# A change to a kernel

A Trainium2 kernel in raw Bass. Each change is traced through the code before it is run; then its result is given, and at the end why.

## The inputs

From the reference program:

~~~python
kernel_name = 'mk_conv_attn_hybrid_d2_conv_nchw128_r2_04ec46'
~~~

The reference program's inputs, by name, type and shape:

~~~text
x: float32 [8, 64, 32, 32]
L0_conv_offset_w: float32 [18, 64, 3, 3]
L0_conv_offset_b: float32 [18]
L0_conv_weight: float32 [64, 64, 3, 3]
L0_conv_bias: float32 [64]
L1_attn_w_q: float32 [1024, 64]
L1_attn_w_k: float32 [1024, 64]
L1_attn_w_v: float32 [1024, 64]
L1_attn_w_o: float32 [64, 1024]
L1_ffn_sigma: float32 [16]
L1_ffn_phi: float32 [2048, 16]
L1_ffn_M_u: float32 [4, 3, 64, 64]
L1_ffn_M_phi_plus: float32 [4, 16, 64, 64]
L1_ffn_M_phi_minus: float32 [4, 16, 64, 64]
L1_ffn_log_weights: float32 [4]
L1_ffn_gumbel: float32 [4]
~~~

## The kernel

This version passes the check below. Parts that the changes do not touch are left out, as marked.

~~~python
from contextlib import ExitStack
import numpy as np
import concourse.bass as bass
from concourse import mybir
F32 = mybir.dt.float32
BF16 = mybir.dt.bfloat16
F32R = mybir.dt.float32r
I32 = mybir.dt.int32
ALU = mybir.AluOpType
ACT = mybir.ActivationFunctionType
AX = mybir.AxisListType
P = 128
B, C, H, W = 8, 64, 32, 32
S = H * W
G = B // 2
NT = S // P
# ... lines 17 to 19 left out
NCH = -(-PIX // P)
# ... lines 21 to 25 left out
HB = 512
MASKED = -1.0e30
# ... lines 28 to 37 left out
def wait_apart(eng, sem, value, apart):
    eng.wait_ge(sem, value)
    eng.sem_inc(apart, 1)
def open_memory(nc, ctx, stage):
    def sb(name, shape, dt=F32):
        return ctx.enter_context(nc.sbuf_tensor(f"{stage}_{name}", shape, dt))
# ... lines 44 to 48 left out
def offsets_stage(nc, m, d):
    with ExitStack() as ctx:
        sb, ps, sem = open_memory(nc, ctx, "offsets")
# ... lines 52 to 64 left out
        offS = sb("offS", [36, S])
# ... lines 66 to 78 left out
        s_const = sem("const")
        s_w = sem("w")
        s_zero = sem("zero")
        s_dve = sem("dve")
        s_apart = sem("apart")
# ... lines 84 to 97 left out
        with nc.Block() as block:
            @block.vector
            def _(dve):
                dve.memset(xpad[:, :, :], 0.0).then_inc(s_zero, 1)
                dve.memset(offw[:, :, :], 0.0).then_inc(s_zero, 1)
                dve.memset(zrow[:, :], 0.0).then_inc(s_zero, 1)
# ... lines 104 to 108 left out
        with nc.Block() as block:
            @block.sync
            def _(sp):
                for g in range(G):
                    sp.dma_start(m.X[:, g, :], d.x[2 * g:2 * g + 2].rearrange("b c h w -> (b c) (h w)")).then_inc(s_x, 16)
                sp.dma_start(pair_avg[:, :], d.pair_avg).then_inc(s_const, 16)
# ... lines 115 to 117 left out
                sp.dma_start(base[:, :, :, :], d.base).then_inc(s_const, 16)
                sp.dma_start(rowbase[:, :], d.rowbase).then_inc(s_const, 16)
                sp.dma_start(m.ident[:, :], d.ident).then_inc(s_const, 16)
                sp.wait_ge(s_zero, 3)
                for corner in range(4):
                    shift = HP * (corner // 2) + corner % 2
                    for n, first in ((FRONT - shift, 0), (shift, FRONT - shift + B * PIX)):
                        if n:
                            sp.dma_start(d.table[first:first + n, corner, :], zrow[0:n, :]).then_inc(s_ends, 16)
# ... lines 127 to 142 left out
                sp.wait_ge(s_const, 64)
            @block.vector
            def _(dve):
                do = Chain(dve, s_dve)
                dve.wait_ge(s_x, 16 * G)
                for g in range(G):
                    for h in range(2):
                        ins = dve.bn_stats(stats[:, g, h, :], m.X[:, g, h * HB:(h + 1) * HB])
# ... lines 151 to 160 left out
                do(dve.tensor_tensor(var[:, :], mv[:, :, 1], dev[:, :], ALU.add))
                dve.sem_inc(s_sq, 1)
                dve.wait_ge(s_avg, 2)
                do(dve.tensor_scalar(var[:, :], psA[:, G:2 * G], GN_EPS, None, ALU.add))
# ... lines 165 to 167 left out
                dve.wait_ge(s_const, 64)
                N = 11
                with dve.Fori(0, G) as g:
                    step = Chain(dve, s_dve, g * N + do.n)
                    dve.wait_ge(s_pixps, 3 * g + 3)
                    dve.tensor_scalar(xpad[:, 1:H + 1, 1:W + 1], m.X[:, g, :].rearrange("p (h w) -> p h w", h=H),
# ... lines 174 to 176 left out
                    step(dve.tensor_tensor(at[:, :, :, :, :].rearrange("p t b k y -> p (t b k y)"),
                                           psT[:, 0:NT * 36],
                                           base[:, :, :, :].rearrange("p t b o -> p (t b o)"), ALU.add))
# ... lines 180 to 189 left out
                    step(dve.tensor_scalar(near_, far_, -1.0, 1.0, ALU.mult, ALU.add))
# ... lines 191 to 197 left out
                    step(dve.scalar_tensor_tensor(
                        out=idxf[:, g, :, :, :].rearrange("p t b k -> p (t b k)"),
                        in0=fl[:, :, :, :, 0].rearrange("p t b k -> p (t b k)"), scalar=float(HP),
                        in1=fl[:, :, :, :, 1].rearrange("p t b k -> p (t b k)"), op0=ALU.mult, op1=ALU.add))
# ... lines 202 to 204 left out
                do(dve.tensor_tensor(flat, flat, rowbase[:, :], ALU.add))
                do(dve.tensor_copy(m.IDX[:, :, :, :].rearrange("p n b k -> p (n b k)"), flat))
            @block.tensor
            def _(pe):
                pe.wait_ge(s_const, 64)
# ... lines 210 to 214 left out
                with pe.Fori(0, G) as g:
# ... lines 216 to 234 left out
                    wait_apart(pe, s_offread, g + 1, s_apart)
# ... lines 236 to 239 left out
            def _(act):
# ... lines 241 to 243 left out
                with act.Fori(0, G) as g:
# ... lines 245 to 248 left out
                    for k, w, n in ((0, 4, P), (1, 4, P), (2, 1, P), (2, 1, PIX - (NCH - 1) * P)):
# ... lines 250 to 253 left out
                        first = 4 * k if n == P else NCH - 1
                        ins = act.activation(pixT[0:n, first:first + w, :].rearrange("p a b -> p (a b)"),
                                             psP[0:n, k, (first % 4) * P:(first % 4 + w) * P], ACT.Copy)
                        if k < 2 or n < P:
                            ins.then_inc(s_pixT, 1)
def deform_stage(nc, m, d):
    with ExitStack() as ctx:
        sb, ps, sem = open_memory(nc, ctx, "deform")
# ... lines 262 to 296 left out
        s_apart = sem("apart")
# ... lines 298 to 315 left out
        with nc.Block() as block:
# ... lines 317 to 335 left out
            def _(pool):
                with pool.Fori(0, G * NT) as it:
                    for r in range(2):
                        wait_apart(pool, s_gfree[r], it + 1, s_apart)
                        pool.tensor_copy(idx[:, r, :], m.IDX[:, it, r, :]).then_inc(s_idx, 1)
                        wait_apart(pool, s_idx, 2 * it + r + 1, s_apart)
# ... lines 342 to 347 left out
            def _(dve):
# ... lines 349 to 353 left out
                with dve.Fori(0, G) as g:
                    with dve.Fori(0, NT) as t:
                        for r in range(2):
# ... lines 357 to 362 left out
                            step(dve.tensor_tensor(half[:, :, :, :].rearrange("p k q c -> p k (q c)"),
                                                   gat[:, r, :, 0:2, :].rearrange("p k q c -> p k (q c)"),
                                                   gat[:, r, :, 2:4, :].rearrange("p k q c -> p k (q c)"), ALU.add))
                            dve.sem_inc(s_gfree[r], 1)
                            dve.wait_ge(s_smpT, 2 * it + r + 1)
                            dve.tensor_tensor(smp[:, r, :].rearrange("p (k c) -> p k c", k=K2), half[:, :, 0, :],
                                              half[:, :, 1, :], ALU.add).then_inc(s_smp, 1)
# ... lines 370 to 375 left out
                        dve.sem_inc(s_apart, 1)
# ... lines 377 to 379 left out
                        step(dve.tensor_scalar(var[:, :], mv[:, :, 1], LN_EPS, None, ALU.add))
# ... lines 381 to 391 left out
            def _(pe):
                pe.wait_ge(s_w, 48)
                with pe.Fori(0, G * NT) as it:
# ... lines 395 to 411 left out
                    wait_apart(pe, s_xn, it + 1, s_apart)
# ... lines 413 to 416 left out
            def _(act):
                with act.Fori(0, G) as g:
                    with act.Fori(0, NT) as t:
                        it = g * NT + t
                        act.wait_ge(s_res, 2 * it + 2)
                        act.activation(xs[:, :], m.X[:, g, bass.ds(t * P, P)], ACT.Copy).then_inc(s_xs, 1)
# ... lines 423 to 431 left out
                            act.activation(m.T[:, g * 2 + (r + 1), t, :], psR[:, r, 0:C], ACT.Copy).then_inc(s_out, 1)
                        act.wait_ge(s_var, it + 1)
                        act.activation(std[:, :], var[:, :], ACT.Sqrt).then_inc(s_std, 1)
                        act.wait_ge(s_xnT, it + 1)
                        act.wait_ge(s_st, 16 * it + 16)
                        act.activation(xT[0:C, :, :], psX[0:C, :, :], ACT.Copy).then_inc(s_xh, 1)
STEPS = [(0,), (3,), (1,), (2,), (4, 5), (7, 6)]
NS = len(STEPS)
UNITS = {
    0: [[("rope", 0), ("max", 7)], [("max", 6), ("rope", 1)], [("rope", 2), ("max", 5, 1)], [("max", 4, 0), ("rope", 3)],
        [("max", 3, 2), ("v", 0)], [("row",), ("out",), ("v", 1)]],
    1: [[("max", 7)], [("max", 6)], [("max", 5)], [("max", 4, 0), ("max", 2)], [("max", 3, 1)], [("row",), ("out",)]],
}
LAST_MAX = [[u for units in UNITS[h] for u in units if u[0] == "max"][-1] for h in range(2)]
FIRST_MAX = [[u for units in UNITS[h] for u in units if u[0] == "max"][0] for h in range(2)]
BODY_HEADS = 4
UPPER_AT = {1: 0, 2: 1, 3: 2, 4: 3}
SLOTS = 3
PV_LAG = 2
PV_AT = {(0, "end"): -2, (1, "before"): -1, (2, "end"): 0, (3, "end"): 1, (4, "end"): 2, (5, "end"): 3}
LEAVE_AT = 1
ORDER = [(h, j, u) for h in range(BODY_HEADS) for j in range(NS) for u in [("S", j)] + UNITS[h % 2][j]]
AHEAD = [(2, NS - 1, ("rope", r)) for r in range(4)] + [(2, NS - 1, ("v", 0)), (2, NS - 1, ("v", 1))] + \
        [(3, NS - 1, u) for units in UNITS[1] for u in units if u[0] in ("max", "row")]
N_BODY, N_AHEAD = len(ORDER), len(AHEAD)
assert N_BODY % SLOTS == 0
BY_ACT = ("S", "row")
def reads_before(units, n, by_act):
    return sum((u[0] in BY_ACT) == by_act for _, _, u in units[:n])
ACT_AHEAD, DVE_AHEAD = reads_before(AHEAD, N_AHEAD, True), reads_before(AHEAD, N_AHEAD, False)
ACT_BODY, DVE_BODY = reads_before(ORDER, N_BODY, True), reads_before(ORDER, N_BODY, False)
def columns(step):
    tiles = STEPS[step]
    if len(tiles) == 1:
        width = S - P * tiles[0]
        lead = HB - width // 2 if width > HB else 0
        return lead, [(tiles[0], P * tiles[0], lead, lead + width)]
    if tiles[0] > tiles[1]:
        return P, [(tiles[0], S - 2 * P, 0, 2 * P), (tiles[1], P * tiles[1], 2 * P, 2 * P + S - P * tiles[1])]
    first = S - P * tiles[0]
    return 0, [(tiles[0], P * tiles[0], 0, first), (tiles[1], P * tiles[1], first, first + S - P * tiles[1])]
def by_bank(first, end):
    return [(max(first, c), min(end, c + HB)) for c in range(0, S, HB) if max(first, c) < min(end, c + HB)]
def widths(step):
    return sum(S - P * j for j in STEPS[step])
def places(kind):
    return [i for i, (_, _, u) in enumerate(ORDER) if u[0] == kind]
def attention_stage(nc, m, d):
    NIT = B * HEADS // BODY_HEADS
    CB = HEADS // BODY_HEADS
    poff, pstep, ptot = {}, [], 0
    for tiles in STEPS:
        if tiles[0] % 4 == 3:
            ptot += P
        pstep.append(ptot)
        for j in tiles:
            poff[j] = ptot
            ptot += S - P * j
    with ExitStack() as ctx:
        sb, ps, sem = open_memory(nc, ctx, "attention")
        xb = sb("xb", [P, 2, S], F32R)
        wt = sb("wt", [P, 2, 2, 5, P], F32R)
        wo = sb("wo", [E + 1, HEADS, E + 1])
        cosT = sb("cosT", [P, S])
        sinT = sb("sinT", [P, S])
        KA = sb("KA", [P, 4, S], F32R)
        QA = sb("QA", [P, 4, S], F32R)
        KB = sb("KB", [P, 4, S], F32R)
        QB = sb("QB", [P, 4, S], F32R)
        tA = sb("tA", [P, 2, HB])
        tB = sb("tB", [P, 2, HB])
        qk = sb("qk", [P, 2, HB])
        probs = sb("probs", [P, 2, S])
        probs_h = sb("probs_h", [P, ptot], F32R)
        probs_l = sb("probs_l", [P, ptot], F32R)
        Vh = sb("Vh", [P, 2, NT, 2, E + 1], F32R)
        Vl = sb("Vl", [P, 2, NT, 2, E], F32R)
        yT = sb("yT", [E + 1, 2, S])
        scaled = sb("scaled", [P, NT, C])
        mx = sb("mx", [P, 2, NT])
# ... lines 512 to 519 stand in the diff
        s_init = sem("init")
        s_zero = sem("zero")
        s_ones = sem("ones")
        s_apart = sem("apart")
        s_in = [sem("in0"), sem("in1")]
        s_full = sem("full")
        s_act = sem("act")
        s_dve = sem("dve")
        s_hi = sem("hi")
        s_pv = sem("pv")
        s_lo = sem("lo")
        s_sum = sem("sum")
        s_H = sem("H")
        s_dup = sem("dup")
        s_L = sem("L")
        s_low = sem("low")
        s_rec = sem("rec")
        s_mx = sem("mx")
        s_y = sem("y")
        with nc.Block() as block:
            @block.sync
            def _(sp):
                sp.wait_ge(s_init, 4)
                for h in range(2):
# ... lines 544 to 551 stand in the diff
                pool.memset(Vl[:, :, :, :, :].bitcast(F32), 0.0).then_inc(s_init, 1)
                pool.memset(wo[:, :, :], 0.0).then_inc(s_init, 1)
                pool.wait_ge(s_init, 3)
                pool.memset(wo[E:E + 1, :, E:E + 1], 1.0).then_inc(s_init, 1)
                pool.wait_ge(s_init, 4)
                pool.memset(probs_l[:, :].bitcast(F32), 0.0).then_inc(s_ones, 1)
                pool.memset(probs_h[:, :].bitcast(F32), 1.0).then_inc(s_ones, 1)
                pool.wait_ge(s_ones, 2)
                for j in (3, 7):
                    pool.memset(probs_h[:, poff[j] - P:poff[j]].bitcast(F32), 0.0).then_inc(s_ones, 1)
            @block.vector
            def _(dve):
                for t in (QB, KB):
                    dve.memset(t[E:P, 0:4:2, :].bitcast(F32), 0.0)
                    dve.memset(t[0:E, 1:4:2, :].bitcast(F32), 0.0).then_inc(s_zero, 1)
                dve.wait_ge(s_zero, 2)
# ... lines 568 to 575 stand in the diff
        def v_columns(slot):
            return pss[:, slot, :].rearrange("p (t b a e) -> p t b a e", t=4, b=2, a=2)[:, :, 1, :, :]
        with nc.Block() as block:
            @block.sync
            def _(sp):
                def load(r, image, pair):
                    sp.dma_start(xb[:, r, :].bitcast(F32), d.xn[image]).then_inc(s_in[r], 16)
                    sp.dma_start(wt[:, r, :, :, :].rearrange("p s a n -> p (s a n)").bitcast(F32),
                                 d.wsplit[pair].rearrange("p s n -> p (s n)")).then_inc(s_in[r], 16)
                def copy(pp, w, done):
                    sp.wait_ge(s_H, done)
                    for n in range(2):
                        rows, others = slice(E * n, E * n + E), slice(E * (1 - n), E * (1 - n) + E)
                        src = (KA, QA)[w][rows, 2 * pp + n, :]
                        dst = KB[rows, 2 * pp + n, :] if w == 0 else QA[others, 2 * pp + n, :]
                        sp.dma_start(dst.bitcast(F32), src.bitcast(F32)).then_inc(s_dup, 16)
                load(0, 0, 0)
                load(1, 0, 1)
                for w in range(2):
                    copy(0, w, 2 * w + 4)
                sp.wait_ge(s_full, 6)
                load(0, 0, 2)
                v1, v0 = [i for i, (_, _, u) in enumerate(ORDER) if u == ("v", 1)]
                with sp.Fori(0, B) as b:
                    with sp.Fori(0, CB) as c:
                        it = b * CB + c
                        for pp, last_v in ((1, v1), (0, v0)):
                            for w in range(2):
                                copy(pp, w, 8 * it + (4 * (2 - pp) + 2 * w + 4))
                            sp.wait_ge(s_full, it * N_BODY + (N_AHEAD + last_v + 1))
                            cc = c + (2 - pp)
                            load(pp, (b + cc // CB) % B, (cc % CB) * 2 + pp)
                sp.wait_ge(s_in[0], 32 * NIT + 64)
                sp.wait_ge(s_in[1], 32 * NIT + 32)
                sp.wait_ge(s_dup, 64 * (2 * NIT + 1))
            @block.tensor
            def _(pe):
                def unit(h, u, slot, it, head=None):
                    kind = u[0]
                    out = pss[:, slot, :]
                    nh = (h + 1) % BODY_HEADS
                    pp = 1 - h // 2
                    if kind == "S":
                        j = u[1]
                        if j == 0:
                            pe.wait_ge(s_L, 4 * (2 * it + h // 2) + 4)
                            pe.wait_ge(s_act, it * ACT_BODY + (ACT_AHEAD + ROW_READ[h]))
                        for kt_, q0, c0, c1 in columns(j)[1]:
                            for a, (kt, qt) in enumerate(((KA, QA), (KB, QB))):
                                for p0, p1 in by_bank(c0, c1):
# ... lines 626 to 632 stand in the diff
                            pe.wait_ge(s_dup, 64 * (2 * it + (h + 1) // 2) + 64)
                            pe.wait_ge(s_L, 4 * (2 * it + (h + 1) // 2) + 2)
                        first = 0
                        for i in u[1:]:
# ... lines 637 to 647 stand in the diff
                            ins = pe.matmul(out[0:2, i * P:(i + 1) * P], mx_b[:, nh % 2, i, :], identb[:, :],
                                            start=True, stop=True)
                    elif kind == "rope":
                        w, c = divmod(u[1], 2)
                        if u[1] == 0:
                            pe.wait_ge(s_in[pp], 32 * (it + 1 + h // 2))
                        for a in range(2):
                            for part in range(2):
                                ins = pe.matmul(out[:, a * HB:(a + 1) * HB], wt[:, pp, part, 2 * (1 - w) + a, :],
                                                xb[:, pp, c * HB:(c + 1) * HB], start=(part == 0), stop=(part == 1))
                    elif kind == "v":
                        for t in range(4):
                            tok = (4 * u[1] + t) * P
                            for part in range(2):
                                ins = pe.matmul(out[:, 2 * t * P:2 * (t + 1) * P], xb[:, pp, tok:tok + P],
                                                wt[:, pp, part, 3:5, :].rearrange("p a n -> p (a n)"),
                                                start=(part == 0), stop=(part == 1))
                    elif kind == "out":
                        project(out, (h - 1) % 2, BODY_HEADS * it + h + 1, head)
                        return
                    ins.then_inc(s_full, 1)
                def project(out, buffer, count, head):
                    pe.wait_ge(s_y, count)
                    for t in range(NT):
                        ins = pe.matmul(out[:, t * P:t * P + E + 1], yT[:, buffer, t * P:(t + 1) * P], wo[:, head, :],
                                        start=True, stop=True)
                    ins.then_inc(s_full, 1)
                keys = [kt_ for tiles in STEPS for kt_ in tiles]
                last_key = [kt_ for kt_ in keys if kt_ < 4][-1], keys[-1]
                def pv(it, h, j):
                    pe.wait_ge(s_lo, BODY_HEADS * NS * it + NS * h + j + 3 + NS)
                    if j == 0 and (h >= 0):
                        pe.wait_ge(s_y, BODY_HEADS * it + h + 1)
                    for kt_ in STEPS[j]:
                        q = poff[kt_] - P * kt_
                        for a, (v, cols, pr) in enumerate(((Vh, E + 1, probs_h), (Vl, E, probs_h), (Vh, E + 1, probs_l))):
                            for c0, c1 in by_bank(P * kt_, S):
                                c0 = min(c0, c1 - 2 * P)
                                ins = pe.matmul(psY[0:cols, c0:c1], v[:, (h % BODY_HEADS) // 2, kt_, h % 2, :], pr[:, q + c0:q + c1],
                                                start=(a == 0 and j == 0),
                                                stop=(a == 2 and kt_ == last_key[c1 // HB - 1]),
                                                skip_group_check=True)
                    ins.then_inc(s_pv, 1)
                def pv_due(it, n, place):
                    h, j, _ = ORDER[n]
                    if (j, place) in PV_AT:
                        step = PV_AT[j, place]
                        pv(it, h - (step < 0), step % NS)
                for n, (h, _, u) in enumerate(AHEAD):
                    if n >= SLOTS:
                        by_act = AHEAD[n - SLOTS][2][0] in BY_ACT
                        pe.wait_ge(s_act if by_act else s_dve, reads_before(AHEAD, n - SLOTS, by_act) + 1)
                    unit(h, u, n % SLOTS, -1)
                    if u == ("v", 1):
                        for j in range(NS - PV_LAG):
                            pv(0, -1, j)
                with pe.Fori(0, B) as b:
                    with pe.Fori(0, CB) as c:
                        it = b * CB + c
                        for n, (h, j, u) in enumerate(ORDER):
                            pv_due(it, n, "before" if u[0] == "S" else None)
                            if n >= SLOTS:
                                by_act = ORDER[n - SLOTS][2][0] in BY_ACT
                                count = reads_before(ORDER, n - SLOTS, by_act) + 1
                                pe.wait_ge(s_act if by_act else s_dve,
                                           it * (ACT_BODY if by_act else DVE_BODY) + ((ACT_AHEAD if by_act else DVE_AHEAD) + count))
                            elif n == 0:
                                pe.wait_ge(s_act, it * ACT_BODY + ACT_AHEAD)
                                pe.wait_ge(s_dve, it * DVE_BODY + DVE_AHEAD)
                            unit(h, u, (N_AHEAD + n) % SLOTS, it, (BODY_HEADS * c + HEADS - 1) % HEADS if h == 0 else BODY_HEADS * c + (h - 1))
                            pv_due(it, n, "after" if u[0] == "S" else None)
                            pv_due(it, n, "end" if n + 1 == N_BODY or ORDER[n + 1][2][0] == "S" else None)
                for j in range(NS - PV_LAG, NS):
                    pv(NIT, -1, j)
                pe.wait_ge(s_act, NIT * ACT_BODY + ACT_AHEAD)
                pe.wait_ge(s_dve, NIT * DVE_BODY + DVE_AHEAD)
                project(pss[:, 0, :], 1, BODY_HEADS * NIT + 1, HEADS - 1)
            @block.scalar
            def _(act):
                def leave(it, h):
                    act.wait_ge(s_pv, BODY_HEADS * NS * it + NS * h + 2 * NS)
                    act.activation(yT[:, h % 2, :], psY[0:E + 1, :], ACT.Copy).then_inc(s_y, 1)
                def unit(h, u, slot, n, it):
                    nh = (h + 1) % BODY_HEADS
                    pp = 1 - h // 2
                    if u[0] == "S":
                        j = u[1]
                        width = widths(j)
                        lead, _ = columns(j)
                        act.wait_ge(s_full, n + 1)
                        act.wait_ge(s_lo, BODY_HEADS * NS * it + NS * h + j + 1 + NS)
                        act.activation(probs[:, j % 2, 0:width], pss[:, slot, lead:lead + width], ACT.Exp,
                                       scale=float(E) ** -0.5)
                        act.wait_ge(s_pv, BODY_HEADS * NS * it + NS * h + j + 1)
                        act.activation(probs_h[:, pstep[j]:pstep[j] + width], pss[:, slot, lead:lead + width], ACT.Exp,
                                       scale=float(E) ** -0.5).then_inc(s_act, 1)
                    if u[0] == "row":
                        row = 0 if nh % 2 else E
                        act.wait_ge(s_full, n + 1)
                        act.activation(QB[row:row + 2, nh, :], pss[0:2, slot, :], ACT.Copy, scale=-1.0).then_inc(s_act, 1)
                    if u[0] == "v":
                        act.wait_ge(s_full, n + 1)
                        act.activation(Vh[:, pp, 4 * u[1]:4 * u[1] + 4, :, 0:E],
                                       v_columns(slot), ACT.Copy).then_inc(s_hi, 1)
                def upper(r, R, pp):
                    w, c = divmod(r, 2)
                    dst, cols = (KA, QA)[w], slice(c * HB, (c + 1) * HB)
                    act.wait_ge(s_sum, R + r + 3)
                    act.activation(dst[0:E, 2 * pp, cols], qk[0:E, r % 2, :], ACT.Copy)
                    act.activation(dst[E:P, 2 * pp + 1, cols], qk[E:P, r % 2, :], ACT.Copy).then_inc(s_H, 1)
                for n, (h, _, u) in enumerate(AHEAD):
                    if n in (4, 5):
                        for r in (2 * (n - 4), 2 * (n - 4) + 1):
                            upper(r, 0, 0)
                    unit(h, u, n % SLOTS, n, -1)
                with act.Fori(0, NIT) as it:
                    for n, (h, j, u) in enumerate(ORDER):
                        unit(h, u, (N_AHEAD + n) % SLOTS, it * N_BODY + (N_AHEAD + n), it)
                        if u[0] == "S" and j == LEAVE_AT:
                            leave(it, h - 1)
                        if (n + 1 == N_BODY or ORDER[n + 1][2][0] == "S") and h % 2 == 0 and j in UPPER_AT:
                            upper(UPPER_AT[j], 8 * it + (4 if h == 0 else 8), 1 - h // 2)
                leave(NIT, -1)
            @block.vector
            def _(dve):
                def add_out(slot, image, before):
                    out = pss[:, slot, :].rearrange("p (t c) -> p t c", t=NT)
                    dve.reciprocal(rec[:, :], out[:, :, E]).then_inc(s_rec, 1)
                    dve.wait_ge(s_rec, 2 * before + 1)
                    dve.tensor_tensor(scaled[:, :, :], out[:, :, 0:E], rec[:, :].unsqueeze(2).to_broadcast([P, NT, E]),
                                      ALU.mult).then_inc(s_rec, 1)
                    dve.wait_ge(s_rec, 2 * before + 2)
                    dve.sem_inc(s_dve, 1)
                    t = m.T[:, image, :, :].rearrange("p t c -> p (t c)")
                    dve.tensor_tensor(t, t, scaled[:, :, :].rearrange("p t c -> p (t c)"), ALU.add)
                def unit(h, u, slot, n, R, hi, image=None, before=None):
# ... lines 784 to 795 stand in the diff
                        r = u[1]
                        cols = slice((r % 2) * HB, (r % 2 + 1) * HB)
                        dve.wait_ge(s_sum, R + r + 1)
                        dve.tensor_tensor(tA[:, r % 2, :], pss[:, slot, 0:HB], cosT[:, cols], ALU.mult)
                        dve.tensor_tensor(tB[:, r % 2, :], pss[:, slot, HB:2 * HB], sinT[:, cols],
                                          ALU.mult).then_inc(s_dve, 1)
                    if u[0] == "v":
                        tiles = slice(4 * u[1], 4 * u[1] + 4)
                        dve.wait_ge(s_hi, hi)
                        dve.tensor_tensor(Vl[:, pp, tiles, :, :],
                                          v_columns(slot),
                                          Vh[:, pp, tiles, :, 0:E].bitcast(F32), ALU.subtract).then_inc(s_dve, 1)
                    if u[0] == "out":
                        add_out(slot, image, before)
                def split_maxima(h, seen, before):
                    nh = (h + 1) % BODY_HEADS
                    dve.wait_ge(s_dve, seen)
                    dve.tensor_copy(mx_b[:, nh % 2, :, 0], mx[:, nh % 2, :]).then_inc(s_mx, 1)
                    dve.wait_ge(s_mx, before + 1)
                    dve.tensor_tensor(mx_b[:, nh % 2, :, 1], mx[:, nh % 2, :], mx_b[:, nh % 2, :, 0],
                                      ALU.subtract).then_inc(s_mx, 1)
                for n, (h, _, u) in enumerate(AHEAD):
                    unit(h, u, n % SLOTS, n, 0, u[1] + 1 if u[0] == "v" else 0)
                    if u == LAST_MAX[1]:
                        split_maxima(h, DVE_AHEAD, 0)
                with dve.Fori(0, B) as b:
                    with dve.Fori(0, CB) as c:
                        it = b * CB + c
                        for n, (h, j, u) in enumerate(ORDER):
                            parts = sum(v[0] in ("v",) for _, _, v in ORDER[:n]) + 1
                            unit(h, u, (N_AHEAD + n) % SLOTS, it * N_BODY + (N_AHEAD + n), 8 * it + (4 if h < 2 else 8),
                                 4 * it + (2 + parts), b + (c + CB - 1) // CB if h == 0 else b + 1,
                                 BODY_HEADS * it + h)
                            if u == LAST_MAX[h % 2]:
                                split_maxima(h, it * DVE_BODY + (DVE_AHEAD + MAX_READ[h]), 2 * BODY_HEADS * it + 2 * h + 2)
                            if n + 1 == N_BODY or ORDER[n + 1][2][0] == "S":
                                at = reads_before(ORDER, ORDER.index((h, j, ("S", j))), True) + 1
                                dve.wait_ge(s_act, it * ACT_BODY + (ACT_AHEAD + at))
                                cols = slice(pstep[j], pstep[j] + widths(j))
                                dve.tensor_tensor(probs_l[:, cols], probs[:, j % 2, 0:widths(j)],
                                                  probs_h[:, cols].bitcast(F32), ALU.subtract).then_inc(s_lo, 1)
                dve.wait_ge(s_full, N_AHEAD + N_BODY * NIT + 1)
                add_out(0, B, BODY_HEADS * NIT)
            @block.gpsimd
            def _(pool):
                def add(r, read, R):
                    pool.wait_ge(s_dve, read)
                    pool.tensor_tensor(qk[:, r % 2, :], tA[:, r % 2, :], tB[:, r % 2, :], ALU.add).then_inc(s_sum, 1)
                def lower(r, R, pp):
                    w, c = divmod(r, 2)
                    cols = slice(c * HB, (c + 1) * HB)
                    pool.wait_ge(s_H, R + r + 3)
                    pool.wait_ge(s_sum, R + min(r + 2, 4) + 2)
                    for n in range(2):
                        rows, others = slice(E * n, E * n + E), slice(E * (1 - n), E * (1 - n) + E)
                        slot = 2 * pp + n
                        dst, up = (KA[others, slot, cols], KA) if w == 0 else (QB[rows, slot, cols], QA)
                        pool.tensor_tensor(dst, qk[rows, r % 2, :], up[rows, slot, cols].bitcast(F32),
                                           ALU.subtract).then_inc(s_low, 1)
                        pool.wait_ge(s_low, 2 * R + 2 * r + n + 1)
                    pool.sem_inc(s_L, 1)
                def pair(reads, R, pp):
                    add(0, reads[0], R)
                    add(1, reads[1], R)
                    for r in range(4):
                        lower(r, R, pp)
                        if r < 2:
                            add(r + 2, reads[r + 2], R)
                pair(range(1, 5), 0, 0)
                ropes = places("rope")
                with pool.Fori(0, NIT) as it:
                    for k in range(2):
                        reads = [it * DVE_BODY + (DVE_AHEAD + reads_before(ORDER, n, False) + 1) for n in ropes[4 * k:4 * k + 4]]
                        pair(reads, 8 * it + (4 if k == 0 else 8), 1 - k)
def after(h, kind, by_act, back=0):
    n = [i for i, (hh, _, u) in enumerate(ORDER) if hh == h % BODY_HEADS and u[0] == kind][-1]
    return reads_before(ORDER, n + 1, by_act) - ((ACT_BODY if by_act else DVE_BODY) if h < 0 else 0)
ROW_READ = [after(h - 1, "row", True) for h in range(BODY_HEADS)]
MAX_READ = [after(h, "max", False) for h in range(BODY_HEADS)]
SEGMENTS = [(0, 64, 3), (64, 128, 2), (128, 256, 1), (256, 512, 0)]
LN_AT = 8
PHI = HB + 2 * P
def spectral_stage(nc, m, d):
    with ExitStack() as ctx:
        sb, ps, sem = open_memory(nc, ctx, "spectral")
# ... lines 881 to 899 left out
        s_zero = sem("zero")
        s_dve = sem("dve")
        s_apart = sem("apart")
        s_sq = sem("sq")
        s_ex = sem("ex")
        def norm(dve, g, count):
# ... lines 906 to 910 left out
            dve.sem_inc(s_apart, 1)
# ... lines 912 to 915 left out
            step(dve.tensor_scalar(var[:, :, :], mv[:, :, :, 1], LN_EPS, None, ALU.add))
# ... lines 917 to 927 left out
        with ExitStack() as pre:
# ... lines 929 to 946 left out
            with nc.Block() as block:
# ... lines 948 to 965 left out
                def _(pool):
                    pool.memset(mixu[:, :, :, :, :], 0.0).then_inc(s_zero, 1)
                    pool.wait_ge(s_w, 16 * 6)
                    pool.wait_ge(s_zero, 1)
                    for n in range(2 * NSC):
# ... lines 971 to 973 left out
                        pool.tensor_tensor(part[:, odd], mp[:, i], mm[:, i], ALU.subtract if odd else ALU.add).then_inc(s_part, 1)
# ... lines 975 to 988 left out
                def _(dve):
# ... lines 990 to 996 left out
                    do(dve.tensor_tensor(lw[:, :], lw[:, :], gum[:, :], ALU.add))
                    do(dve.tensor_reduce(top[:, 0:1], lw[:, :], AX.X, ALU.max))
# ... lines 999 to 1001 left out
                    do(dve.tensor_reduce(top[:, 0:1], soft[:, :], AX.X, ALU.add))
                    do(dve.reciprocal(top[:, 1:2], top[:, 0:1]))
                    do(dve.tensor_scalar(soft[:, :], soft[:, :], top[:, 1:2], None, ALU.mult))
                    do(dve.tensor_reduce(top[:, 0:1], soft[:, :], AX.X, ALU.max))
# ... lines 1006 to 1011 left out
                    do(dve.tensor_tensor(w[:, :], w[:, :], soft[:, :], ALU.add))
                    dve.wait_ge(s_zero, 1)
# ... lines 1014 to 1019 left out
                    for n in range(2 * NSC):
                        i, odd = divmod(n, 2)
                        dve.wait_ge(s_part, n + 1)
                        if i:
                            dve.scalar_tensor_tensor(out=cum[:, odd], in0=part[:, odd], scalar=w[:, i:i + 1],
                                                     in1=cum[:, odd], op0=ALU.mult, op1=ALU.add).then_inc(s_cum, 1)
                        else:
                            dve.tensor_scalar(cum[:, odd], part[:, odd], w[:, 0:1], None, ALU.mult).then_inc(s_cum, 1)
                        if odd:
                            if i:
                                do(dve.scalar_tensor_tensor(out=cumu[:, :, :], in0=mu[:, i], scalar=w[:, i:i + 1],
                                                            in1=cumu[:, :, :], op0=ALU.mult, op1=ALU.add))
# ... lines 1032 to 1042 left out
        uT = sb("uT", [P, 2 + S])
# ... lines 1044 to 1057 left out
        s_full = sem("full")
# ... lines 1059 to 1068 left out
        with nc.Block() as block:
# ... lines 1070 to 1074 left out
            def _(dve):
                dve.memset(uT[:, 0:2], 0.0).then_inc(s_zero, 1)
                dve.sem_inc(s_full, 8)
# ... lines 1078 to 1081 left out
        with nc.Block() as block:
            @block.sync
            def _(sp):
                with sp.Fori(0, G) as g:
                    for k in range(KF):
                        sp.wait_ge(s_full, 64 * g + 4 * k + 4)
# ... lines 1088 to 1105 left out
            def _(pe):
                with pe.Fori(0, G) as g:
                    def conv(k):
                        pe.wait_ge(s_tz[k % 2], 64 * KF // 2 * g + 64 * (k // 2) + 64)
                        for e in range(4):
# ... lines 1111 to 1114 left out
                            for n, (x, y) in enumerate(((0, 0), (0, 1), (1, 0))):
                                for a in range(4):
                                    first = min(P * a, HB - 2 * P)
                                    lag = off + first - P * a
                                    ins = pe.matmul(psE[:, e, first:HB], up[:, x, src, a, :],
                                                    tz[:, k % 2, y, odd, lag:lag + HB - first],
                                                    start=(n == 0 and a == 0), stop=(n == 2 and a == 3))
                            ins.then_inc(s_full, 1)
                    def mix_in(k):
                        pe.wait_ge(s_lo, 64 * g + 4 * k + 8)
                        for odd in range(2):
                            for c, (lo, hi, scales) in enumerate(SEGMENTS):
                                for p in ((slice(0, 2),) if hi - lo <= P else (slice(0, 1), slice(1, 2))):
                                    ins = pe.matmul(segment(c)[:, 2 * p.start:2 * p.stop, :],
                                                    mix[:, k, scales, odd, :, :].rearrange("p a c -> p (a c)"),
                                                    eo[:, k % 2, odd, p, :, lo:hi].rearrange("q a b n -> q (a b) n"),
                                                    start=False, stop=(k == KF - 1 and odd == 1), skip_group_check=True)
# ... lines 1132 to 1146 left out
                    for c, (lo, hi, scales) in enumerate(SEGMENTS):
                        for p in range(2):
                            for b in range(2):
                                for i in range(3):
                                    f = 2 + p - i + 2 * lo
                                    pe.matmul(segment(c)[:, 2 * p + b, :], mixu[:, b, scales, i, :],
                                              uT[:, f:f + 2 * (hi - lo) - 1:2],
                                              start=(i == 0 and b == 0 and (p == 0 or c == 3) and c != 1), stop=False,
                                              skip_group_check=True)
                    pe.wait_ge(s_traw, g + 1)
                    for c, (lo, hi, scales) in enumerate(SEGMENTS):
                        for p in range(2):
                            for b in range(2):
                                for t in range(lo // C, hi // C):
                                    pe.matmul(segment(c, slice(0, C))[:, 2 * p + b, C * t - lo:C * t - lo + C],
                                              traw[:, t, b, :], m.ident[:, p:P:2], start=False, stop=False,
                                              skip_group_check=True)
# ... lines 1164 to 1171 left out
            def _(act):
                with act.Fori(0, G) as g:
                    act.wait_ge(s_uTps, g + 1)
                    act.activation(uT[:, 2:2 + S], psE[:, 0:2, :].rearrange("p a n -> p (a n)"), ACT.Copy).then_inc(s_uT, 1)
# ... lines 1176 to 1178 left out
                    for k in range(KF):
                        act.wait_ge(s_mix, KF * g + k + 1)
                        for e in range(4):
                            act.wait_ge(s_full, 64 * g + 4 * k + e + 9)
# ... lines 1183 to 1192 left out
            def _(dve):
                with dve.Fori(0, G) as g:
# ... lines 1195 to 1212 left out
                    for c, (lo, hi, _) in enumerate(SEGMENTS):
                        ins = dve.tensor_tensor(
                            fin[:, :, lo:hi, :].rearrange("c b n a -> c a b n"),
                            segment(c, slice(0, C)).rearrange("p (a b) n -> p a b n", a=2),
                            low[:, 4 * lo:4 * hi].rearrange("p (a b n) -> p a b n", a=2, b=2), ALU.add)
                    ins.then_inc(s_fin, 1)
def program(nc, a, out):
# ... lines 1220 to 1226 left out
    d.perm, d.masks = a["perm"], a["masks"]
    d.table = nc.dram_tensor("table", (FRONT + B * PIX, 4, C), F32).ap()
    d.xn = nc.dram_tensor("xn", (B, P, S), F32).ap()
# ... lines 1230 to 1232 left out
    with ExitStack() as ctx:
        sb, ps, sem = open_memory(nc, ctx, "kept")
        m.ident = sb("ident", [P, P])
        m.T = sb("T", [P, B + 1, NT, C])
        with ExitStack() as conv:
            sbc, _, _ = open_memory(nc, conv, "conv")
            m.X = sbc("X", [P, G, S])
# ... lines 1240 to 1245 left out
def constants():
# ... lines 1247 to 1256 left out
    theta = (np.arange(S, dtype=f)[:, None] * angle[None, :]).astype(np.float64)
# ... lines 1258 to 1265 left out
    masks = np.zeros((P, 2, P), f)
    masks[:, 0] = np.where(p[None, :] > p[:, None], MASKED, 0)
    masks[:, 1] = np.where(p[:, None] > p[None, :], MASKED, 0)
    return dict(
        pair_avg=np.where(p[:, None] // 2 == p[None, :] // 2, 0.5, 0).astype(f),
        base=base.reshape(P, NT, 2, 18), rowbase=np.repeat(rowbase, P, 0), ident=np.eye(P, dtype=f),
        cos=np.ascontiguousarray(cos[feat // 2]), sin=np.ascontiguousarray(sign * sin[feat // 2]), perm=perm, masks=masks)
def layouts(i):
# ... lines 1274 to 1279 left out
    phi = i["L1_ffn_phi"][:S].reshape(HB, 2, KF).transpose(2, 1, 0)
# ... lines 1281 to 1303 left out
~~~

## The check

Each version is built for the chip and then run in the instruction-level simulator with its race detector on. The run must end, and the outputs must be finite and agree with the reference within bounds. A version can fail by a data race, a semaphore race, a deadlock, NaN or inf, wrong values, a read of memory that it has not written, or a refusal by the build. The simulator fills memory that was never written with NaN and refuses most reads of bytes that still belong to an earlier tile.

## Change 1, to the kernel above

~~~diff
--- before.py
+++ after.py
@@ -512,8 +512,10 @@
         mx_b = sb("mx_b", [P, 2, NT, 2], BF16)
         rec = sb("rec", [P, NT])
         identb = sb("identb", [P, P], BF16)
-        mask_f = sb("mask_f", [P, 2, P])
-        mask_b = sb("mask_b", [P, 2, P], BF16)
+        mask_f = sb("mask_f", [P, P])
+        mask_b = sb("mask_b", [P, P], BF16)
+        mask_q = sb("mask_q", [P, S])
+        masked = sb("masked", [P, P * NT * (NT + 1) // 2], mybir.dt.uint8)
         pss = ps("pss", [P, SLOTS, S])
         psY = ps("psY", [P, S])
         s_const = sem("const")
@@ -544,8 +546,9 @@
                     sp.dma_start(wo[0:E, h::2, 0:E], d.wo[E * h:E * h + E]).then_inc(s_const, 16)
                 sp.dma_start(cosT[:, :], d.cos).then_inc(s_const, 16)
                 sp.dma_start(sinT[:, :], d.sin).then_inc(s_const, 16)
-                sp.dma_start(mask_f[:, :, :], d.masks).then_inc(s_const, 16)
-                sp.wait_ge(s_const, 80)
+                sp.dma_start(mask_q[:, S - P:S], d.masks[:, 0, :]).then_inc(s_const, 16)
+                sp.dma_start(mask_f[:, :], d.masks[:, 1, :]).then_inc(s_const, 16)
+                sp.wait_ge(s_const, 96)
             @block.gpsimd
             def _(pool):
                 pool.memset(Vh[:, :, :, :, :].bitcast(F32), 1.0).then_inc(s_init, 1)
@@ -568,8 +571,9 @@
                 dve.memset(KB[E:E + 2, 0:4:2, :].bitcast(F32), 1.0)
                 dve.memset(KB[0:2, 1:4:2, :].bitcast(F32), 1.0).then_inc(s_zero, 1)
                 dve.tensor_copy(identb[:, :], m.ident[:, :]).then_inc(s_zero, 1)
-                dve.wait_ge(s_const, 80)
-                dve.tensor_copy(mask_b[:, :, :], mask_f[:, :, :]).then_inc(s_zero, 1)
+                dve.wait_ge(s_const, 96)
+                dve.memset(mask_q[:, 0:S - P], 0.0).then_inc(s_zero, 1)
+                dve.tensor_copy(mask_b[:, :], mask_f[:, :]).then_inc(s_zero, 1)
                 dve.sem_inc(s_lo, 2 + NS)
                 dve.sem_inc(s_sum, 2)
                 dve.sem_inc(s_H, 2)
@@ -626,7 +630,7 @@
                                     pe.matmul(out[:, p0:p1], kt[:, h, P * kt_:P * kt_ + P],
                                               qt[:, h, q0 + p0 - c0:q0 + p1 - c0], start=(a == 0), stop=(a == 1))
                             d0 = c0 + P * kt_ - q0
-                            ins = pe.matmul(out[:, d0:d0 + P], identb[:, :], mask_b[:, 1, :], start=False, stop=True,
+                            ins = pe.matmul(out[:, d0:d0 + P], identb[:, :], mask_b[:, :], start=False, stop=True,
                                             skip_group_check=True)
                     elif kind == "max":
                         if u == FIRST_MAX[h % 2]:
@@ -637,11 +641,9 @@
                             width = (i + 1) * P
                             for p0, p1 in by_bank(first, first + width):
                                 p1 = max(p1, p0 + 2 * P)
-                                pe.matmul(out[:, p0:p1], QA[:, nh, i * P:(i + 1) * P], KA[:, nh, p0 - first:p1 - first],
-                                          start=True, stop=True)
+                                ins = pe.matmul(out[:, p0:p1], QA[:, nh, i * P:(i + 1) * P],
+                                                KA[:, nh, p0 - first:p1 - first], start=True, stop=True)
                             first += width
-                            ins = pe.matmul(out[:, first - P:first], identb[:, :], mask_b[:, 0, :],
-                                            start=False, stop=True, skip_group_check=True)
                     elif kind == "row":
                         pe.wait_ge(s_mx, 2 * BODY_HEADS * it + 2 * h + 4)
                         for i in range(NT):
@@ -784,12 +786,14 @@
                     nh = (h + 1) % BODY_HEADS
                     pp = 1 - h // 2
                     if u[0] not in BY_ACT:
-                        dve.wait_ge(s_full, n + 1)
+                        wait_apart(dve, s_full, n + 1, s_apart)
                     if u[0] == "max":
                         first = 0
                         for i in u[1:]:
-                            ins = dve.tensor_reduce(mx[:, nh % 2, i:i + 1], pss[:, slot, first:first + (i + 1) * P], AX.X,
-                                                    ALU.max)
+                            ins = dve.tensor_tensor_reduce(
+                                masked[:, P * i * (i + 1) // 2:P * (i + 1) * (i + 2) // 2], pss[:, slot, first:first + (i + 1) * P],
+                                mask_q[:, S - (i + 1) * P:S], 1.0, 2 * MASKED, ALU.add, ALU.max,
+                                accum_out=mx[:, nh % 2, i:i + 1])
                             first += (i + 1) * P
                         ins.then_inc(s_dve, 1)
                     if u[0] == "rope":
~~~

### Trace

1. The diff, hunk by hunk.
 - Allocation: `mask_f` and `mask_b` shrink to [P, P]; `mask_q` [P, S] fp32 and `masked` [P, 4608] uint8 are new.
 - Sync setup: one mask DMA becomes two (into `mask_q[:, S - P:S]` and `mask_f`), and the wait on `s_const` goes from 80 to 96.
 - Vector setup: the wait goes to 96, a memset of `mask_q[:, 0:S - P]` increments `s_zero`, and the `mask_b` copy becomes 2-D.
 - PE "S": `mask_b[:, 1, :]` becomes `mask_b[:, :]`.
 - PE "max": the mask matmul is removed and `ins` becomes the last score matmul.
 - Vector unit: `wait_apart` on `s_full` with `s_apart`, and `tensor_reduce` becomes `tensor_tensor_reduce` with `accum_out`.

2. Does the stage still fit? S is 1024. E is 64, because `out[:, :, 0:E]` is added to C = 64 columns. HEADS is 16, because `L1_attn_w_q` has 1024 rows and E is 64.
 - Bytes per partition: xb 8192, wt 10240, wo 4160, cosT and sinT 8192, the four K/Q buffers 65536, tA/tB/qk 12288, probs 8192.
 - `ptot` is 128*36 + 256 = 4864, so probs_h and probs_l take 38912.
 - Vh 8320, Vl 8192, yT 8192, scaled 2048, mx, mx_b and rec 160, identb 256.
 - These total 182880. The new masks take 512 + 256 + 4096 + 4608 = 9472, giving 192352.
 - Kept: ident 512 and `m.T` 9*8*64*4 = 18432, giving 211296.
 - The Trainium skill puts the usable size near 208 KiB, which leaves about 1,500 bytes. All listed sizes are multiples of 32, so padding adds nothing at that grain. `m.X` cannot be live here: 16384 more would have overflowed the earlier version too (203360 + 16384). The sum fits on the printed allocations.

3. Do the setup counts agree? The sync engine issues two `wo` DMAs, cos, sin, `mask_q` and `mask_f`: six times 16 is 96. Both waits ask for the full 96, so no partial completion can meet them.

4. Is all of `mask_q` written before its first read? Columns 896:1024 come from the DMA and 0:896 from the memset, disjoint and together complete. The wait at 96 stands before the memset, and the reads are in the next `nc.Block`. `identb`, copied by the vector engine in the same setup block, likewise crosses only that block boundary before the PE uses it. `mask_b` copies `mask_f` after the wait, so it holds `d.masks[:, 1, :]`, the half that step "S" used.

5. Can the extra `s_zero` increment upset a wait? The printed wait is `dve.wait_ge(s_zero, 2)`, after the two increments of the loop over QB and KB. The new increment is issued by the same engine after that wait, so the value 2 can only come from the loop.

6. Does the "max" PE code still fill what is read?
 - `("max", 7)`: width 1024, banks (0,512) and (512,1024); `ins` is the second.
 - `("max", 4, 0)`: tile 4 writes 0:512 and, widened, 512:768. Then `first` is 640 and tile 0 writes 640:896 with `KA[:, nh, 0:256]`. The reads are 0:640 and 640:768. Tile 0 overwrites the spare columns 640:768, and its `start=True` clears bits in the bank but not data, as the Trainium skill's PSUM page states, so columns 512:640 keep their scores.
 - `("max", 5, 1)`: 0:512, 512:768, then 768:1024. `("max", 3, 2)`: 0:512, then 512:896.
 Nothing now accumulates onto these columns. `ins.then_inc(s_full, 1)` sits on the last matmul, and the skill states that matmuls complete in program order, so the increment covers the whole unit.

7. Is the mask the same mask? Output partitions are queries and columns are keys. The removed matmul of `identb` with `mask_b[:, 0, :]` added row q of masks[0] to the last P columns. The new operand `mask_q[:, S - (i + 1) * P:S]` has width (i+1)*P: for i = 0 it is 896:1024, only the diagonal block; for i = 4 it is 384:1024, 512 zeros then the block; for i = 7 it is 0:1024. The block is `np.where(p[None, :] > p[:, None], MASKED, 0)`, which masks later keys. The alignment is right.

8. Are the operands legal? `in0` is fp32 PSUM and `in1` fp32 SBUF, so only one tensor comes from PSUM, the limit the PSUM page sets. Both outputs are in SBUF, all start at partition 0, and uint8 may start at any byte. The two-SBUF-input quadrant hang does not apply. Arguments read as scale 1.0 and initial value 2 * MASKED = -2e30, with op0 add and op1 max; that position order is not shown elsewhere in the code, and the Trainium skill does not state it.

9. Does the uint8 output harm the maximum? `masked` is never read, so whatever negative scores or -1e30 become there does not matter by itself. `mx` is a separate fp32 `accum_out`. The vector engine computes in fp32, so the maximum should be of the unrounded sums. Whether the simulator accumulates before the cast to uint8 is not visible. The row shift cancels in the softmax, since `rec` divides by the accumulated sum, so even a changed shift would matter only through range and precision. -2e30 is finite and below every score, and each diagonal block leaves at least one unmasked key.

10. Do writes of `masked` collide? The slice for i is 64*i*(i+1) up to 64*(i+1)*(i+2): 0:128, 128:384, ..., 1280:1920, ..., 3584:4608. They are disjoint, and each head uses every i once (7, 6, 5+1, 4+0, 3+2, or 7, 6, 5, 4+0, 2, 3+1). The next head rewrites them only after `split_maxima`, whose `dve.wait_ge(s_dve, seen)` covers that head's last "max" unit. Ordered.

11. Is `mx` complete when read? An accumulator output is two instructions in the skill's account, the second writing `mx`. In a two-tile unit only the last `ins` increments `s_dve`, and the vector queue is strict FIFO. The old pair of reductions had that shape too. What is new is the accumulator write of the last tile, which must carry the increment returned as `ins`. `dve.wait_ge(s_dve, seen)` waits on it before `tensor_copy(mx_b..., mx...)`. The builder's placement of the increment is not shown; an engine-attached update fires on completion, and an instruction with `accum_out` completes with that write. This closes unless the increment is misplaced.

12. Does `wait_apart` add a semaphore fault? It waits on `s_full`, then increments `s_apart`. In this stage only the vector engine increments `s_apart`, and no printed line waits on it. `s_full` is still waited on before every non-ACT unit, so the order is unchanged. It grows by 36 per trip over 32 trips plus the prologue. The PE waits for slots on `s_dve` counts, still one per unit, so no cycle appears.

13. Weighing. No order, count or shape fault was found. The riskiest new access is the `accum_out` write to `mx` beside the discarded uint8 output; it is closed by `dve.wait_ge(s_dve, seen)`. What remains is a refusal of the unfamiliar instruction form, or the margin of about 1,500 bytes. The forecast is that the version passes.

Verdict before the run: it passes the check (chance of passing: 75 in 100).

### Result

The version passed the check. It also gave the right result on a Trainium2 chip.

## Why change 1 passed

A near version failed with a semaphore race:

~~~text
SemaphoreRace: SP (I-959) waits for semaphore $145 attention_const >= 80, which can be met by SP (I-923) (incremented it to 16), SP (I-924) (incremented it to 32), SP (I-925) (incremented it to 48), SP (I-926) (incremented it to 64), SP (I-927) (incremented it to 80) and also by SP (I-924) (incremented it to 32), SP (I-925) (incremented it to 48), SP (I-926) (incremented it to 64), SP (I-927) (incremented it to 80), SP (I-928) (incremented it to 96): on hardware the wait may pass after either.
~~~

From that version to this one:

~~~diff
--- before.py
+++ after.py
@@ -516,5 +516,5 @@
         mask_b = sb("mask_b", [P, P], BF16)
         mask_q = sb("mask_q", [P, S])
-        masked = sb("masked", [P, S], BF16)
+        masked = sb("masked", [P, P * NT * (NT + 1) // 2], mybir.dt.uint8)
         pss = ps("pss", [P, SLOTS, S])
         psY = ps("psY", [P, S])
@@ -549,5 +549,5 @@
                 sp.dma_start(mask_q[:, S - P:S], d.masks[:, 0, :]).then_inc(s_const, 16)
                 sp.dma_start(mask_f[:, :], d.masks[:, 1, :]).then_inc(s_const, 16)
-                sp.wait_ge(s_const, 80)
+                sp.wait_ge(s_const, 96)
             @block.gpsimd
             def _(pool):
@@ -572,5 +572,5 @@
                 dve.memset(KB[0:2, 1:4:2, :].bitcast(F32), 1.0).then_inc(s_zero, 1)
                 dve.tensor_copy(identb[:, :], m.ident[:, :]).then_inc(s_zero, 1)
-                dve.wait_ge(s_const, 80)
+                dve.wait_ge(s_const, 96)
                 dve.memset(mask_q[:, 0:S - P], 0.0).then_inc(s_zero, 1)
                 dve.tensor_copy(mask_b[:, :], mask_f[:, :]).then_inc(s_zero, 1)
@@ -787,10 +787,10 @@
                     pp = 1 - h // 2
                     if u[0] not in BY_ACT:
-                        dve.wait_ge(s_full, n + 1)
+                        wait_apart(dve, s_full, n + 1, s_apart)
                     if u[0] == "max":
                         first = 0
                         for i in u[1:]:
                             ins = dve.tensor_tensor_reduce(
-                                masked[:, 0:(i + 1) * P], pss[:, slot, first:first + (i + 1) * P],
+                                masked[:, P * i * (i + 1) // 2:P * (i + 1) * (i + 2) // 2], pss[:, slot, first:first + (i + 1) * P],
                                 mask_q[:, S - (i + 1) * P:S], 1.0, 2 * MASKED, ALU.add, ALU.max,
                                 accum_out=mx[:, nh % 2, i:i + 1])
~~~

The easiest place to break is the count on `s_const`. Setup issues six DMAs on it: two into `wo`, then `cosT`, `sinT`, `mask_q[:, S - P:S]` and `mask_f`, 16 each, so 96. `sp.wait_ge(s_const, 96)` and `dve.wait_ge(s_const, 96)` need every increment.

The near version issued the same six but waited for 80. Its message names SP (I-959): 80 can be met by I-923 to I-927 or by I-924 to I-928, so the wait does not show that all six are done. Vector's own 80 likely has the same flaw, and `mask_b[:, :]` is copied from `mask_f` behind it. The rule is in the message; the Trainium skill's DMA page agrees that completion is not FIFO per issuing engine. The old 80 was right because five DMAs stood behind it.

The rest also holds. Each `masked` slice has its own bytes, 0:128 up to 3584:4608, so no two tiles of a head share any. `split_maxima` waits on `s_dve` before `mx` is read and before the next head. That the near version's shared `masked[:, 0:(i + 1) * P]` and bare `dve.wait_ge(s_full, n + 1)` would fail alone is not run.

The trace in hindsight. The forecast was right. Step 3 decided it, counting six DMAs to 96; step 10 closed the `masked` reuse. Step 12 is false: "It grows by 36 per trip". `ORDER` has 66 units, of which 28 are `S` or `row`, so 38 pass through `wait_apart` each trip; `s_full` itself grows by 66. The conclusion does not change. Step 2 takes HEADS from the shape of `L1_attn_w_q`, since its definition is not printed. Steps 8, 9 and 11 left open the argument order, the uint8 output and where the `accum_out` increment sits; the simulator pass and the separate right result on the chip settle that this form builds and gives right values, and that the memory fits. The simulator pass settles nothing about the chip.

To carry over. When a change splits or adds a DMA on a shared semaphore, recount all increments and let every wait on it count each one that is ordered neither after the wait nor after the increments that the wait counts, since a smaller value can be met by different subsets.
